# A change to a kernel

A Trainium2 kernel in Tile for eight cores. Each change is traced through the code before it is run; then its result is given, and at the end why.

## The inputs

From the reference program:

~~~python
kernel_name = 'mk_seq_preln_d1_jaxref_r8_300691'
~~~

The reference program's inputs, by name, type and shape, before any split over the cores:

~~~text
L0_attn_x: bfloat16 [16, 256, 128]
L0_attn_W_qkv: bfloat16 [128, 384]
L0_attn_ln_gamma: bfloat16 [8]
L0_attn_ln_beta: bfloat16 [8]
L0_attn_W_proj: bfloat16 [128, 128]
L0_attn_b_proj: bfloat16 [128]
L0_ffn_Wqkv: bfloat16 [6, 128, 3072]
L0_ffn_q_scale: bfloat16 [6, 64]
L0_ffn_k_scale: bfloat16 [6, 64]
L0_ffn_Wo: bfloat16 [6, 1024, 128]
L0_ffn_ln_g: bfloat16 [6, 128]
L0_ffn_ln_b: bfloat16 [6, 128]
L0_ffn_W1: bfloat16 [6, 128, 682]
L0_ffn_b1: bfloat16 [6, 682]
L0_ffn_W2: bfloat16 [6, 341, 128]
L0_ffn_b2: bfloat16 [6, 128]
~~~

## The kernel

This version passes the check below. Parts that the changes do not touch are left out, as marked.

~~~python
import re
from contextlib import nullcontext
import numpy as np
import concourse.tile as tile
from concourse import mybir
BF = mybir.dt.bfloat16
F32 = mybir.dt.float32
A = mybir.AluOpType
F = mybir.ActivationFunctionType
LNEXP = "natural_log_exp_and_others"
GELU = "gelu_and_others"
DEPTH = 6
BIAS = 5.829
POOLQ = (3,)
STICK = 1.895
OFF = {
    "ACT:V": -1.54,
    "ACT:Vm": -6.22,
    "ACT:ct": 1.24,
    "ACT:dlg2": -1.58,
    "ACT:ge": 4.75,
    "ACT:lk": 2.06,
    "ACT:lnlg": -5.63,
    "ACT:lnsq": -1.32,
    "ACT:lq": 19.21,
    "ACT:o0l0": -8.06,
    "ACT:o0l1": -1.36,
    "ACT:o0r0": 0.36,
    "ACT:o0r1": 0.09,
    "ACT:q0l1": -7.97,
    "ACT:q0r0": 4.73,
    "ACT:q0r1": -2.06,
    "ACT:q0s1": -0.26,
    "ACT:rawk": 1.57,
    "ACT:rb0": -1.06,
    "ACT:rb1": 2.40,
    "ACT:rec1": -5.50,
    "ACT:rk": -2.15,
    "ACT:rq": 4.35,
    "ACT:vec": 7.26,
    "DVE:O0n": 1.36,
    "DVE:On": 10.84,
    "DVE:W0c": -6.19,
    "DVE:b1e": 0.71,
    "DVE:cen": -7.97,
    "DVE:hh": 11.29,
    "DVE:inv": -6.91,
    "DVE:kr": -3.83,
    "DVE:mine": 9.39,
    "DVE:ones": 2.89,
    "DVE:q0f": 4.18,
    "DVE:q0n0": -8.60,
    "DVE:q0n1": 17.81,
    "DVE:qsbc": -7.61,
    "DVE:qv": 8.28,
    "DVE:rCk": 8.24,
    "DVE:rawk": 2.63,
    "DVE:rawq": -19.84,
    "DVE:s": 4.03,
    "DVE:selb": -11.73,
    "DVE:selr": 1.11,
    "DVE:t": 8.95,
    "DVE:vTb": 1.55,
    "DVE:x1": 1.06,
    "DVE:x1b": -1.12,
    "DVE:xT": -1.16,
    "DVE:xa": 2.20,
    "DVE:xb": 15.10,
    "DVE:xf": 3.95,
    "DVE:xo": -4.96,
    "PE:O0n|Wp": -13.62,
    "PE:P|Vm": 2.10,
    "PE:W0c|z": -1.17,
    "PE:Ws|xs": -0.45,
    "PE:Wv|xs": 1.49,
    "PE:W|vTb": -8.22,
    "PE:W|xn": 2.83,
    "PE:W|z": 9.44,
    "PE:cen|x1b": 1.98,
    "PE:ct|q0s0": -3.55,
    "PE:ct|q0s1": -3.36,
    "PE:ct|vec": -3.94,
    "PE:ct|xin": -1.93,
    "PE:ct|xo": 4.65,
    "PE:k0m|q0f": 2.77,
    "PE:rec0|selr": 2.81,
    "PE:rk|selb": 4.06,
    "PE:rq|selb": -0.38,
    "PE:sqq|wsel": -0.75,
    "POOL:On": -4.58,
    "POOL:Vm": -8.24,
    "POOL:Ws": -6.03,
    "POOL:hh": -2.97,
    "POOL:qr": -1.06,
    "POOL:qsb": 5.20,
    "POOL:rawq": 21.16,
    "POOL:sqq": 1.81,
    "POOL:v": -2.06,
    "POOL:xf": 0.31,
    "SP:W": -0.08,
    "SP:Wo": 0.41,
    "SP:Wp": -11.33,
    "SP:Wv": -18.27,
    "SP:ct": 6.35,
    "SP:kbd": 8.80,
}
PSUM = {"ev": 2, "so": 3, "ho": 1, "tr": 2}
T = 256
DI = 341
CH = ((0, 128), (128, 128), (256, 85))
def input_shard_spec():
    return {"L0_attn_x": (("core_a", "core_b", "hbm"), None, None)}
def _tables():
    half = np.arange(0, 64, 2, dtype=np.float64)
    inv_freq = 1.0 / 10000.0 ** (half / 64)
    t = np.arange(T, dtype=np.float64)
    ang = inv_freq[:, None] * t[None, :]
    base = (half + 0.4 * 64) / (1.4 * 64)
    power = (t - T // 2) / 16
    sc = base[:, None] ** power[None, :]
    c = np.cos(ang)
    tn = np.sin(ang) / c
    perm = np.arange(T).reshape(2, 4, 32).transpose(0, 2, 1).reshape(-1)
    ctab = np.stack([c * sc, (c / sc)[:, perm]], 1) * 1024.0
    ctab = np.tile(ctab, (4, 1, 1)).reshape(128, 2 * T)
    tk = tn[:, perm]
    ttab = np.tile(np.stack([tn, -tn, tk, -tk], 1), (4, 1, 1)).reshape(128, 4 * T)
# ... lines 128 to 137 left out
    onesc = np.stack([np.tile(((np.arange(32) // 8) == cc) * 1.0, (128, 1)) for cc in range(4)], 1).reshape(128, 128)
    parts = dict(ident=ident, hm=hm, bd8=bd8, onesc=onesc, oneh=oneh, mask=mask, ctab=ctab, ttab=ttab)
    off, o = {}, 0
    for k, v in parts.items():
        off[k] = (o, v.shape[1])
        o += v.shape[1]
    return np.concatenate([np.asarray(v, np.float32) for v in parts.values()], 1), off
def _npbf(x):
    import ml_dtypes
    return x.astype(ml_dtypes.bfloat16)
LN_FUNCS = (F.Ln, F.Exp)
BW = {"SP": 0.05, "ACT": 0.05, "POOL": 0.5}
def _side(t):
    out, cur = [], None
    for tok in t.replace("(", " ( ").replace(")", " ) ").split():
        if tok == "(":
            cur = []
        elif tok == ")":
            out.append(cur)
            cur = None
        elif cur is not None:
            cur.append(tok)
        else:
            out.append([tok])
    return out
def _rearrange(arr, pat, **sizes):
    lhs, rhs = (_side(t) for t in pat.split("->"))
    dims = []
    for grp, n in zip(lhs, arr.shape):
        known = 1
        for x in grp:
            known *= sizes.get(x, 1)
        for x in grp:
            if x not in sizes:
                sizes[x] = n // known
        dims += grp
    arr = arr.reshape([sizes[x] for x in dims])
    order = [x for grp in rhs for x in grp]
    arr = arr.transpose([dims.index(x) for x in order])
    return arr.reshape([int(np.prod([sizes[x] for x in grp])) for grp in rhs])
class View:
    def __init__(self, tile_, arr, ops):
        self.tile, self.arr, self.ops = tile_, arr, ops
    @property
    def shape(self):
        return self.arr.shape
    def __getitem__(self, i):
        return View(self.tile, self.arr[i], self.ops + [lambda v: v[i]])
    def rearrange(self, p, **k):
        return View(self.tile, _rearrange(self.arr, p, **k), self.ops + [lambda v: v.rearrange(p, **k)])
    def unsqueeze(self, i):
        return View(self.tile, np.expand_dims(self.arr, i), self.ops + [lambda v: v.unsqueeze(i)])
    def broadcast_to(self, sh):
        return View(self.tile, np.broadcast_to(self.arr, sh), self.ops + [lambda v: v.broadcast_to(sh)])
    def bitcast(self, dt):
        return View(self.tile, self.arr[:, ::2], self.ops + [lambda v: v.bitcast(dt)])
    def real(self):
        v = self.tile.get()
        for f in self.ops:
            v = f(v)
        return v
class Lazy:
    def __init__(self, make, shape, dtype, name):
        self.make, self.shape, self.dtype, self.name, self.t = make, list(shape), dtype, name, None
        self.arr = np.arange(int(np.prod(shape)), dtype=np.int32).reshape(self.shape)
        self.row = int(np.prod(self.shape[1:]))
    def __getitem__(self, i):
        return View(self, self.arr[i], [lambda v: v[i]])
    def get(self):
        if self.t is None:
            self.t = self.make()
        return self.t
class Op:
    __slots__ = ("eng", "fn", "dur", "preds", "succs", "npred", "ready", "prio", "start", "end", "tab", "mark", "bias",
                 "alloc", "mode", "pos", "outn", "strm", "lab", "dma", "idx", "tiles")
class Rec:
    def __init__(self, nc):
        self.nc = nc
        self.ops, self.acc = [], {}
        self.psum, self.rot, self.tag_of = {}, {}, {}
        self.mark, self.bias = None, 0.0
        for name, eng in (("vector", "DVE"), ("scalar", "ACT"), ("tensor", "PE"), ("gpsimd", "POOL"), ("sync", "SP")):
            setattr(self, name, Eng(self, eng, getattr(nc, name)))
    def tile(self, t, tag, bufs, psum):
        name = t.name
        if psum:
            self.psum[name] = tag
        else:
            self.rot.setdefault((tag, bufs), []).append(name)
    @staticmethod
    def region(v):
        a = v.arr
        f = a[0] % v.tile.row
        return v.tile.name, int(a.flat[0]) // v.tile.row, int(a[-1].flat[0]) // v.tile.row + 1, int(f.min()), int(f.max()) + 1
    def add(self, eng, obj, m, a, k):
        aps = [x for x in list(a) + list(k.values()) if isinstance(x, View)]
        out = k["out"] if "out" in k else a[0]
        op = Op()
        op.outn = out.tile.name
        op.idx, op.eng, op.mark, op.bias = len(self.ops), eng, self.mark, self.bias
        self.mark = None
        real = lambda x: x.real() if isinstance(x, View) else x
        op.fn = lambda: getattr(obj, m)(*[real(x) for x in a], **{n: real(x) for n, x in k.items()})
        op.preds, op.succs, op.tiles = {}, [], set()
        op.tab = op.alloc = op.mode = op.dma = None
        strip = lambda t: re.sub(r"_\d+_\d+$|\d+$", "", t)
        if eng == "PE":
            use = sorted(x.tile.name for x in aps if x.tile.name not in self.psum)
            op.lab = f"PE:{strip(use[0])}|{strip(use[-1])}"
        else:
            op.lab = f"{eng}:{strip(out.tile.name)}"
        free = int(np.prod(out.shape[1:]))
        isps = lambda x: x.tile.name in self.psum
        anyps = any(isps(x) for x in aps)
        if m == "dma_start":
            op.dur = BW[eng]
            n = int(np.prod(out.shape)) * 2
            op.dma = n / 180e3 if "kbd" in out.tile.name else n / 330e3
        elif eng == "PE":
            kk, mm = a[1].shape[0], a[1].shape[-1]
            q = lambda v: 32 if v <= 32 else 64 if v <= 64 else 128
            op.mode = (q(kk), q(mm))
            op.dur = free / 2400 + 0.003
            r0, c0 = self.region(a[1])[1] // 32, self.region(out)[1] // 32
            op.pos = [(r0 + i) * 4 + c0 + j for i in range(op.mode[0] // 32) for j in range(op.mode[1] // 32)]
        elif eng == "ACT":
            op.dur = (0.051 if isps(a[1]) else 0.092) + free / 1200
            if any(isinstance(k.get(x), View) for x in ("bias", "scale")):
                op.dur += 0.093
            f = a[2]
            op.tab = "G" if f == F.Gelu else "L" if f in LN_FUNCS else None
        elif eng == "DVE":
            bf = all(x.tile.dtype == BF for x in aps) and not anyps
            sp = 1.0
            if bf and m == "tensor_tensor":
                sp = 2.0
            elif bf and m in ("tensor_copy", "tensor_scalar", "memset"):
                sp = 4.0
            elif m == "reciprocal":
                sp = 0.125
            op.dur = 0.065 + free / 960 / sp
        else:
            op.dur = 0.03 + free / 1200 if m == "memset" else 0.09 + 2 * free / 1000
        for x in aps:
            wr = x is out
            name, p0, p1, f0, f1 = self.region(x)
            op.tiles.add(name)
            lst = self.acc.setdefault(name, [])
            for (q0, q1, g0, g1, o, w) in lst:
                if (wr or w) and o is not op and p0 < q1 and q0 < p1 and (
                        (f0 < g1 and g0 < f1) or (wr and w and name in self.psum)):
                    self.edge(o, op, raw=w)
            lst.append((p0, p1, f0, f1, op, wr))
            if name in self.psum and len(lst) == 1:
                op.alloc = name
            elif name in self.psum and lst[0][4] is not op:
                self.edge(lst[0][4], op, raw=False)
        self.ops.append(op)
        return op
    def edge(self, a, b, raw=True):
        if a.dma is not None:
            lat = ("d", 0)
        elif a.eng == b.eng:
            lat = 0.0 if a.eng == "PE" or not raw else 0.13
        else:
            lat = 0.18
        cur = b.preds.get(a.idx)
        if cur is None or (isinstance(cur, float) and (isinstance(lat, tuple) or lat > cur)):
            b.preds[a.idx] = lat
    def schedule(self):
        ops = self.ops
        for (tag, bufs), names in self.rot.items():
            for i in range(bufs, len(names)):
                prev = self.acc.get(names[i - bufs], [])
                nxt = self.acc.get(names[i], [])
                if not nxt:
                    continue
                for x in prev:
                    for y in nxt:
                        if x[4] is not y[4] and (y[5] or y is nxt[0]):
                            self.edge(x[4], y[4], raw=False)
        for o, nx in zip(ops, ops[1:]):
            o.succs = []
            if o.mark == "mask":
                for p, lat in nx.preds.items():
                    if p != o.idx:
                        o.preds.setdefault(p, lat)
        ops[-1].succs = []
        for o in ops:
            o.npred = len(o.preds)
            for p, lat in o.preds.items():
                ops[p].succs.append((o, lat))
        full = lambda o, lat: (2.3 + o.dma) if isinstance(lat, tuple) else lat
        indeg = [o.npred for o in ops]
        order = [o for o in ops if o.npred == 0]
        for o in order:
            for s2, _ in o.succs:
                indeg[s2.idx] -= 1
                if indeg[s2.idx] == 0:
                    order.append(s2)
        assert len(order) == len(ops)
        for o in reversed(order):
            o.prio = o.dur + max([full(o, lat) + s2.prio for s2, lat in o.succs], default=0.0)
        for o in ops:
            o.prio += o.bias + OFF.get(o.lab, 0.0)
            o.ready = 0.0
        left = {}
        for o in ops:
            for t in o.tiles:
                if t in self.psum:
                    left[t] = left.get(t, 0) + 1
        slots = {tag: [0.0] * n for tag, n in PSUM.items()}
        tend = {}
        avail = {e: [] for e in ("DVE", "ACT", "PE", "POOL", "SP")}
        free = {e: 0.0 for e in avail}
        for o in ops:
            if o.npred == 0:
                avail[o.eng].append(o)
        rem = [o.npred for o in ops]
        table, gleft, dmafree = "L", 0, 1.0
        lastmode = None
        posfree = [0.0] * 16
        out = []
        n = 0
        INF = 1e18
        while n < len(ops):
            best = None
            for e, lst in avail.items():
                t_e, cand = INF, None
                for o in lst:
                    r = o.ready
                    if o.alloc is not None:
                        sl = slots[self.psum[o.alloc]]
                        r = max(r, min(sl)) if sl else INF
                    if o.tab is not None and table == "G" and o.tab == "L":
                        r = INF
                    if table == "G" and o.alloc is not None and o.mark != "pf" and self.psum[o.alloc] == "so":
                        r = INF
                    if o.tab == "G" and table == "L":
                        r = max(r, free[e]) + 1.28
                    r = max(r, free[e])
                    if r < t_e - 0.03 or (cand is not None and r < t_e + 0.03 and o.prio > cand.prio):
                        t_e, cand = min(r, t_e) if cand is not None and r >= t_e else r, o
                if cand is not None and (best is None or t_e < best[0]):
                    best = (t_e, e)
            assert best is not None and best[0] < INF, "no runnable op"
            t_e, e = best
            cand, cr = None, 0
            for o in avail[e]:
                r = o.ready
                if o.alloc is not None:
                    sl = slots[self.psum[o.alloc]]
                    r = max(r, min(sl)) if sl else INF
                if o.tab == "L" and table == "G":
                    r = INF
                if table == "G" and o.alloc is not None and o.mark != "pf" and self.psum[o.alloc] == "so":
                    r = INF
                pr = o.prio + (STICK if e == "PE" and o.mode == lastmode else 0.0)
                if r <= t_e + 0.03 and (cand is None or pr > cp):
                    cand, cr, cp = o, r, pr
            if cand is None:
                for o in avail[e]:
                    if o.tab == "G" and table == "L":
                        cand, cr = o, o.ready
            o = cand
            avail[e].remove(o)
            start = max(free[e], cr)
            if o.tab == "G" and table == "L":
                out.append((start, len(out), "G"))
                start = max(start, free[e]) + 1.28
                table, gleft = "G", 3
            if e == "PE":
                if lastmode is not None and lastmode != o.mode:
                    start = max([start] + posfree) + 0.1
                lastmode = o.mode
                start = max([start] + [posfree[i] for i in o.pos])
                for i in o.pos:
                    posfree[i] = start + o.dur
            o.start, o.end = start, start + o.dur
            out.append((start, len(out), o))
            if o.tab == "G":
                gleft -= 1
                if gleft == 0:
                    out.append((o.end, len(out), "L"))
                    table = "L"
                    o_end2 = o.end + 1.28
                else:
                    o_end2 = o.end
            elif o.mark == "pregelu" and slots["so"]:
                out.append((o.end, len(out), "G"))
                table, gleft = "G", 3
                o_end2 = o.end + 1.28
            else:
                o_end2 = o.end
            if e == "PE":
                o_end2 = start + 0.026
            free[e] = o_end2
            n += 1
            done = o.end
            if o.dma is not None:
                st = max(o.end + 1.3, dmafree)
                dmafree = st + o.dma
                done = dmafree + 0.9
            if o.alloc is not None:
                sl = slots[self.psum[o.alloc]]
                sl.remove(min(sl))
            for t in o.tiles:
                if t in self.psum:
                    left[t] -= 1
                    tend[t] = max(tend.get(t, 0.0), done)
                    if left[t] == 0:
                        slots[self.psum[t]].append(tend[t] + 0.18)
            for s2, lat in o.succs:
                s2.ready = max(s2.ready, done + (0.0 if isinstance(lat, tuple) else lat))
                rem[s2.idx] -= 1
                if rem[s2.idx] == 0:
                    avail[s2.eng].append(s2)
        out.sort(key=lambda x: (x[0], x[1]))
        return [x[2] for x in out], max(o.end for o in ops)
    def emit(self, tc):
        order, est = self.schedule()
        self.est = est
        with tc.manual_schedule():
            self.nc.scalar.preload_act_table_set(LNEXP)
            for o in order:
                if o == "G":
                    self.nc.scalar.preload_act_table_set(GELU)
                elif o == "L":
                    self.nc.scalar.preload_act_table_set(LNEXP)
                else:
                    o.fn()
class Eng:
    def __init__(self, rec, eng, obj):
        self._r, self._e, self._o = rec, eng, obj
    def __getattr__(self, m):
        return lambda *a, **k: self._r.add(self._e, self._o, m, a, k)
class K:
    def __init__(self, tc, ins, outs):
        self.tc, self.ins, self.outs = tc, ins, outs
        self.nc = Rec(tc.nc)
    def ps(self, tag="tr", shape=(128, 512), dt=F32):
        self.n = getattr(self, "n", 0) + 1
        nm = f"ps{self.n}"
        t = Lazy(lambda: self.pp.tile(list(shape), dt, name=nm, tag=tag, bufs=PSUM[tag]), shape, dt, nm)
        self.nc.tile(t, tag, PSUM[tag], True)
        return t
    SHARE = dict(q0l0="fa", q0l1="fa", q0r0="fb", q0r1="fb", lnlg="fa", lnrs="fb", lk="fa", lq="fa", dlg="fa",
                 o0l0="fa", o0l1="fa", o0r0="fb", o0r1="fb", lnsq="ba", q0s0="ba", q0s1="ba", q0n0="bb", q0n1="bb",
                 xb="bc", z="bd", x1b="bc", q0f="bd2", xn="bc", O0n="bd", xo="bc", xn0="fb",
                 P="sqk", rb0="sqq", rb1="kr")
    TWO = ("fa", "fb", "ba", "bb", "bc", "xs", "xf", "v", "dlg2")
    def w(self, b, name, shape, dt=BF):
        self.n = getattr(self, "n", 0) + 1
        tag = self.SHARE.get(name, name)
        bufs = 2 if tag in self.TWO else 1
        sh, nm = [128] + list(shape), f"{name}_{b}_{self.n}"
        t = Lazy(lambda: self.wp.tile(sh, dt, name=nm, tag=f"{tag}_{b}", bufs=bufs), sh, dt, nm)
        self.nc.tile(t, f"{tag}_{b}", bufs, False)
        return t
    def lt(self, shape, dt, name, tag, bufs=2):
        t = Lazy(lambda: self.lp.tile(list(shape), dt, name=name, tag=tag, bufs=bufs), shape, dt, name)
        self.nc.tile(t, "lp" + tag, bufs, False)
        return t
    def tile(self, shape, dt, name):
        return Lazy(lambda: self.cp.tile(list(shape), dt, name=name), shape, dt, name)
    def hp(self, n=0):
        return nullcontext()
    def setup(self):
        nc, ins = self.nc, self.ins
# ... lines 507 to 511 left out
        self.xin = self.tile([128, 4, 128], BF, name="xin")
        vec0 = self.tile([32, 128], BF, name="vec0")
        vec = self.tile([96, 128], BF, name="vec")
        nc.vector.memset(vec0[:], 0.0)
        nc.vector.memset(vec[:], 0.0)
        nc.sync.dma_start(out=self.xin[:], in_=x[:, :, :].rearrange("b (t p) c -> p (b t) c", p=128))
        ct = self.tile([128, tab.shape[1]], BF, name="ct")
        a0 = off["oneh"][0]
        nc.scalar.dma_start(out=ct[:, 0:a0], in_=dt[:, 0:a0])
        self.W0 = self.tile([128, 384], BF, name="W0")
        nc.sync.dma_start(out=self.W0[:], in_=ins["L0_attn_W_qkv"][:, :])
# ... lines 523 to 526 left out
        self.Wp0 = self.tile([128, 128], BF, name="Wp0")
        nc.sync.dma_start(out=self.Wp0[:], in_=ins["L0_attn_W_proj"][:, :])
        self.c = {k: ct[:, o : o + n] for k, (o, n) in off.items()}
        self.tabs = (ct, dt, a0)
        self.vi = {}
        r = 0
        def put(name, n, src, cols=(0, 128)):
            nonlocal r
            self.vi[name] = r
            g.dma_start(out=vec[r : r + n, cols[0] : cols[1]], in_=src)
            r += n
        self.vi["qs"] = r
        for qk, key in enumerate(("L0_ffn_q_scale", "L0_ffn_k_scale")):
            g.dma_start(out=vec[r : r + 12, :].rearrange("a (q p) -> a q p", q=4),
                        in_=ins[key][:, :].rearrange("l (h p) -> (l h) p", h=2).unsqueeze(1).broadcast_to((12, 4, 32)))
            r += 12
        qsb = self.tile([128, 2, 6, 64], BF, name="qsb")
        for qk, key in enumerate(("L0_ffn_q_scale", "L0_ffn_k_scale")):
            g.dma_start(out=qsb[:, qk], in_=ins[key][:, :].unsqueeze(0).broadcast_to((128, 6, 64)))
        put("lng", 6, ins["L0_ffn_ln_g"][:, :])
        put("lnb", 6, ins["L0_ffn_ln_b"][:, :])
        for ag in range(2):
            for c, (o, n) in enumerate(CH):
                put(f"b1_{ag}{c}", 6, ins["L0_ffn_b1"][:, ag * DI + o : ag * DI + o + n], (0, n))
        self.vec, self.nv, self.qraw, self.vec0 = vec, r, qsb, vec0
        cen = self.tile([128, 128], BF, name="cen")
        ones = self.tile([128, 128], BF, name="ones")
        nc.vector.memset(ones[:], 1.0 / 128)
        nc.vector.tensor_scalar(cen[:], self.c["ident"], 1.0 / 128, None, A.subtract)
        self.c["cen"], self.c["ones"], self.c["seld"] = cen[:], ones[:], self.c["oneh"]
        W0c = self.tile([128, 2, 16, 8], BF, name="W0c")
        self.W0c = W0c
        src = self.W0[:, 0:256].rearrange("p (h d) -> p h d", d=8)
        s0 = self.tile([128, 32], F32, name="s0")
        nc.vector.tensor_reduce(s0[:], src, axis=mybir.AxisListType.X, op=A.add)
        nc.vector.tensor_scalar(s0[:], s0[:], 0.125, None, A.mult)
        nc.vector.tensor_tensor(W0c[:].rearrange("p a h d -> p (a h) d"), src,
                                s0[:].unsqueeze(2).broadcast_to((128, 32, 8)), A.subtract)
        self.hmf = self.tile([128, 4], F32, name="hmf")
        nc.vector.tensor_copy(self.hmf[:], self.c["hm"])
        self.kbd, self.Vm, self.On, self.hh, self.acc = [], [], [], [], []
        for b in range(2):
            vm = self.tile([128, 2, 4, 128], BF, name=f"Vm{b}")
            g.memset(vm[:].rearrange("p a b c -> p (a b c)").bitcast(F32), 0.0)
            self.Vm.append(vm)
        for b in range(2):
            kb = self.tile([128, 4, 2, 2, 4, 128], BF, name=f"kbd{b}")
            g.memset(kb[:].rearrange("p a b c d e -> p (a b c d e)").bitcast(F32), 0.0)
            self.kbd.append(kb)
            on = self.tile([128, 4, 2, 258], BF, name=f"On{b}")
            g.memset(on[:, :, :, ::257], 0.0)
            self.On.append(on)
            hh = self.tile([128, 3, 258], BF, name=f"hh{b}")
            g.memset(hh[:, :, ::257], 0.0)
            g.memset(hh[64:96, 2, 1:257], 1.0)
            self.hh.append(hh)
        self.L = {}
    def setup1(self):
        nc, cp = self.nc, self.cp
        pv = self.ps()
        nc.tensor.matmul(pv[:, 0:32], self.vec0[:], self.c["ident"][0:32, 0:32], start=True, stop=True)
        self.v0 = self.tile([128, 4], F32, name="v0")
        nc.vector.tensor_copy(self.v0[:], pv[:, 0:4])
    def setup2(self):
        nc, cp = self.nc, self.cp
        nv = self.nv
        ct, dt, a0 = self.tabs
        nc.sync.dma_start(out=ct[:, a0:], in_=dt[:, a0:])
        pv = self.ps()
        nc.tensor.matmul(pv[:, 0:nv], self.vec[0:nv, :], self.c["ident"][0:nv, 0:nv], start=True, stop=True)
        self.vT = self.tile([128, nv], F32, name="vT")
        nc.vector.tensor_copy(self.vT[:], pv[:, 0:nv])
        self.vTb = self.tile([128, nv], BF, name="vTb")
        nc.vector.tensor_copy(self.vTb[:], pv[:, 0:nv])
        selb = self.tile([128, 4, 4, 32], BF, name="selb")
        selr = self.tile([128, 4, 2, 2, 64], BF, name="selr")
        idv = self.c["ident"].rearrange("p (j c x) -> p c j x", c=2, j=2)
        nc.vector.tensor_copy(selb[:], self.c["ident"].rearrange("p (g x) -> p g x", g=4)[:, :, 0:4].unsqueeze(3)
                              .broadcast_to((128, 4, 4, 32)))
        for j in range(2):
            nc.vector.tensor_copy(selr[:, :, j], idv[:, :, j, 0:4].rearrange("p c r -> p r c").unsqueeze(3)
                                  .broadcast_to((128, 4, 2, 64)))
        self.c["selb"] = selb[:].rearrange("p a b c -> p (a b c)")
        self.c["selr"] = selr[:].rearrange("p a b c d -> p (a b c d)")
    def setup3(self):
        nc, cp = self.nc, self.cp
        q0 = self.vi["qs"]
        qv = self.tile([128, 24], F32, name="qv")
        t1 = self.tile([128, 24], F32, name="t1")
        nc.vector.tensor_tensor(t1[:], self.vT[:, q0 : q0 + 24], self.vT[:, q0 : q0 + 24], A.mult)
        nc.vector.tensor_scalar(t1[:], t1[:], 1e-24, 2e-12, A.is_lt, A.mult)
        nc.vector.tensor_tensor(qv[:], self.vT[:, q0 : q0 + 24], t1[:], A.add)
        nc.vector.scalar_tensor_tensor(qv[:], qv[:], 2.0**-20, qv[:], A.mult, A.mult)
        inv = self.tile([128, 24], F32, name="inv")
        nc.vector.reciprocal(inv[:], qv[:])
        self.wsel = self.tile([128, 24, 32], BF, name="wsel")
        nc.vector.tensor_tensor(self.wsel[:], self.c["oneh"].unsqueeze(1).broadcast_to((128, 24, 32)),
                                inv[:].unsqueeze(2).broadcast_to((128, 24, 32)), A.mult)
        t2 = self.tile([128, 768], F32, name="t2")
# ... lines 626 to 628 left out
        self.qsb = self.tile([128, 2, 6, 2, 32], BF, name="qsbc")
        nc.vector.tensor_tensor(self.qsb[:].rearrange("p a b c d -> p (a b c d)"), qf, t2[:], A.add)
    def load_layer(self, l):
        nc, ins = self.nc, self.ins
        n = lambda s: f"{s}{l}"
        W = self.lt([128, 2048], BF, n("W"), "W", 1)
# ... lines 635 to 650 left out
    def prep_layer(self, l):
        nc = self.nc
        n = lambda s: f"{s}{l}"
        L = self.L[l]
        W, W1 = L["W"], L["W1"]
        Ws = self.lt([128, 2, 4, 2, 4, 32], BF, n("Ws"), "Ws")
        for qk in (1, 0):
            for h in range(2):
                nc.gpsimd.tensor_tensor(
                    Ws[:, qk, :, h],
                    W[:, qk * 1024 : qk * 1024 + 1024].rearrange("p (g r h d) -> p g r h d", g=4, r=4, h=2)[:, :, :, h],
                    self.qsb[:, qk, l, h].unsqueeze(1).unsqueeze(1).broadcast_to((128, 4, 4, 32)), A.mult)
        b1 = self.lt([128, 6], F32, n("b1e"), "b1e")
        pb = self.ps()
        for ag in range(2):
            for c, (o, k) in enumerate(CH):
                nc.tensor.matmul(pb[0:k, ag * 3 + c : ag * 3 + c + 1], W1[:, ag * DI + o : ag * DI + o + k],
                                 self.vTb[:, self.vi["lnb"] + l : self.vi["lnb"] + l + 1], start=True, stop=True)
        vi = self.vi["b1_00"] + l
        bv = b1[:].rearrange("p (a c) -> p a c", a=2)
        pbv = pb[:, 0:6].rearrange("p (a c) -> p a c", a=2)
        vv = self.vT[:, vi : vi + 31 : 6].rearrange("p (a c) -> p a c", a=2)
        nc.vector.tensor_tensor(bv[:, :, 0:2], pbv[:, :, 0:2], vv[:, :, 0:2], A.add)
        nc.vector.tensor_tensor(bv[0:85, :, 2], pbv[0:85, :, 2], vv[0:85, :, 2], A.add)
        L["Ws"], L["b1"] = Ws, b1
    def act(self, out, in_, f, **kw):
        return self.nc.scalar.activation(out, in_, f, **kw)
    def ln(self, b, xb, out, g=None):
        nc = self.nc
        xc = self.ps("ho")
        nc.tensor.matmul(xc[:, 0:T], self.c["cen"], xb, start=True, stop=True)
        sq = self.w(b, "lnsq", [T])
        self.act(sq[:], xc[:, 0:T], F.Square)
        va = self.ps()
        nc.tensor.matmul(va[:, 0:T], self.c["ones"], sq[:], start=True, stop=True)
        lg = self.w(b, "lnlg", [T], F32)
        self.act(lg[:], va[:, 0:T], F.Ln, bias=1e-5)
        rs = self.w(b, "lnrs", [T], F32)
        if g is not None:
            nc.mark = "pregelu"
        self.act(rs[:], lg[:], F.Exp, scale=-0.5)
        if g is None:
            out(xc[:, 0:T], rs[:])
        else:
            nc.vector.scalar_tensor_tensor(out, xc[:, 0:T], g, rs[:], A.mult, A.mult)
    def attn0(self, b):
        nc, c = self.nc, self.c
        px = self.ps(dt=BF, shape=(128, 1024))
        for t in range(2):
            nc.tensor.transpose(px[:, 128 * t : 128 * t + 128], self.xin[:, 2 * b + t, :], c["ident"])
        xT = self.w(b, "xT", [T], F32)
        nc.vector.tensor_copy(xT[:], px[:, 0:T])
        xb = self.w(b, "xb", [T])
        nc.vector.tensor_copy(xb[:], px[:, 0:T])
        z = self.w(b, "z", [T])
        self.ln(b, xb[:], lambda xc, rs: nc.vector.tensor_tensor(z[:], xc, rs, A.mult))
        yield
        gam = self.v0[:, 0:1]
        bet = self.v0[:, 1:2]
        qn = []
        for qk in range(2):
            pq = self.ps("so")
            nc.tensor.matmul(pq[:, 0:T], self.W0c[:, qk].rearrange("p h d -> p (h d)"), z[:], start=True, stop=True)
            sq = self.w(b, f"q0s{qk}", [T])
            self.act(sq[:], pq[:, 0:T], F.Square)
            pv = self.ps()
            nc.tensor.matmul(pv[:, 0:T], c["bd8"], sq[:], start=True, stop=True)
            lg = self.w(b, f"q0l{qk}", [T], F32)
            self.act(lg[:], pv[:, 0:T], F.Ln, bias=1e-5)
            rs = self.w(b, f"q0r{qk}", [T], F32)
            self.act(rs[:], lg[:], F.Exp, scale=-0.5)
            q = self.w(b, f"q0n{qk}", [T])
            nc.vector.scalar_tensor_tensor(q[:], pq[:, 0:T], gam, rs[:], A.mult, A.mult)
            qn.append(q)
        q = self.w(b, "q0f", [T])
        nc.vector.tensor_scalar(q[:], qn[0][:], bet, None, A.add)
        km = self.w(b, "k0m", [4, T])
        hmf = self.hmf
        for cc in range(4):
            nc.vector.tensor_scalar(km[:, cc], qn[1][:], bet, hmf[:, cc : cc + 1], A.add, A.mult)
        Vm = self.Vm[b]
        for w2 in range(2):
            pv = self.ps("ev")
            nc.tensor.matmul(pv[:, 0:128], z[:, 128 * w2 : 128 * w2 + 128], self.W0[:, 256:384], start=True, stop=True)
            for cc in range(4):
# ... lines 736 to 739 left out
        P = self.w(b, "P", [4, 4, 2, 64])
        for Rp in range(2):
            S = [self.ps("so") for _ in range(2)]
            for cc in range(4):
                for w2 in range(2):
                    for u in range(2):
                        for Ri in range(2):
                            R = 2 * Rp + Ri
# ... lines 748 to 754 left out
        O = [self.ps("so") for _ in range(2)]
# ... lines 756 to 765 left out
        On = self.w(b, "O0n", [2, 2, 64])
# ... lines 767 to 781 left out
        xf = self.w(b, "xf", [T + 1], F32)
        xs = self.w(b, "xs", [T + 1])
        nc.gpsimd.memset(xf[0:64, T : T + 1], 0.0)
        nc.gpsimd.memset(xf[64:128, 0:1], 0.0)
        def skew(xc, rs):
            nc.vector.tensor_tensor(xf[0:64, 0:T], xc[0:64, :], rs[0:64, :], A.mult)
            nc.vector.tensor_tensor(xf[64:128, 1 : T + 1], xc[64:128, :], rs[64:128, :], A.mult)
            nc.vector.tensor_copy(xs[:], xf[:])
# ... lines 790 to 792 left out
    def layer(self, b, l):
        nc, c = self.nc, self.c
        L = self.L[l]
        xs = self.xs[b]
# ... lines 797 to 801 left out
        kr = self.w(b, "kr", [4, 2, T])
        def rawp(qk):
            for g in range(4):
                pq = self.ps("ev")
                for h in range(2):
                    o = pq[:, h * T : h * T + T]
                    nc.tensor.matmul(o if qk == 0 else o.rearrange("p (v a w) -> p v a w", v=2, w=4),
                                     L["Ws"][:, qk, g, h].rearrange("p r d -> p (r d)"), x0 if qk == 0 else xp,
                                     start=True, stop=True)
                self.act(raw[qk][:, g].rearrange("p h t -> p (h t)"), pq[:], F.Copy)
                eng = nc.vector if qk == 1 else nc.gpsimd
                r2 = raw[qk][:, g].rearrange("p h t -> p (h t)")
                eng.tensor_tensor(sq[qk][:, g].rearrange("p h t -> p (h t)"), r2, r2, A.mult)
# ... lines 815 to 829 left out
                        nc.tensor.matmul(pr[:, gi * T : gi * T + T], c["selb"][:, 128 * g : 128 * g + 128], rr[:],
                                         start=True, stop=True)
# ... lines 832 to 834 left out
        qr = self.w(b, "qr", [4, 2, T])
# ... lines 836 to 865 left out
        V = self.w(b, "V", [8, 4, 64])
        Wv = L["Wv"][:].rearrange("p (g r d) -> p r g d", g=4, r=4)
        for w2 in range(4):
            pv = self.ps("ev")
# ... lines 870 to 884 left out
        P = self.w(b, "P", [4, 8, 64])
        for g in range(4):
            S = self.ps("so")
# ... lines 888 to 898 left out
        On = self.On[b]
        for j in range(2):
# ... lines 901 to 913 left out
            for rp in range(2):
                pr = self.ps("ev")
                for ri in range(2):
                    r = 2 * rp + ri
                    nc.tensor.matmul(pr[:, ri * T : ri * T + T], c["selr"][js, 128 * (2 * r + j) : 128 * (2 * r + j) + 128],
                                     rec[js], start=True, stop=True)
                self.act(rb[:, 2 * rp : 2 * rp + 2], pr[:].rearrange("p (r t) -> p r t", r=2), F.Copy)
                O = [self.ps("so") for _ in range(2)]
# ... lines 922 to 949 left out
        hh = self.hh[b]
# ... lines 951 to 953 left out
                p = self.ps("so")
# ... lines 955 to 971 left out
        xf = self.w(b, "xf", [T + 1], F32)
        nc.vector.tensor_tensor(xf[:], y2[:, 0 : T + 1], xa[:], A.add)
        self.xf[b], self.xs[b] = xf, xsn
        yield
    def fin(self, b):
        nc = self.nc
        xo = self.w(b, "xo", [T])
        xf, x1 = self.xf[b], self.x1[b]
        nc.vector.tensor_tensor(xo[0:64, :], xf[0:64, 0:T], x1[0:64, :], A.add)
        nc.vector.tensor_tensor(xo[64:128, :], xf[64:128, 1 : T + 1], x1[64:128, :], A.add)
        for t in range(2):
            pt = self.ps(dt=BF, shape=(128, 1024))
            nc.tensor.transpose(pt[:, 0:128], xo[:, t::2], self.c["ident"])
            nc.vector.tensor_copy(self.mine[:, b, t], pt[:, 0:128])
        yield
# ... lines 987 to 1016 left out
    def run(self):
        tc, nc = self.tc, self.nc
        with tc.sbuf_pool(name="cp", bufs=1) as self.cp, tc.sbuf_pool(name="lp", bufs=2) as self.lp, \
                tc.sbuf_pool(name="wp", bufs=1) as self.wp, tc.psum_pool(name="pp", bufs=6) as self.pp:
            self.mine = self.tile([128, 2, 2, 128], BF, name="mine")
# ... lines 1022 to 1037 left out
def kernel(tc: tile.TileContext, ins: dict, outs: list) -> None:
    K(tc, ins, outs).run()
~~~

## The check

Each version is built for the chip and then run in the instruction-level simulator with its race detector on. The run must end, and the outputs must be finite and agree with the reference within bounds. A version can fail by a data race, a semaphore race, a deadlock, NaN or inf, wrong values, a read of memory that it has not written, or a refusal by the build. The simulator fills memory that was never written with NaN and refuses most reads of bytes that still belong to an earlier tile. Tile gives a tile its slot at its first write; tiles of one tag take their slots in the order in which the code first writes them, while other ready work may be reordered; a deadlock over slots is found when the kernel is built. The race detector takes semaphore waits and drains, with what follows from them, as order. Queue order serves between TensorE's matmuls and transposes, except in the row-tile case below; on another engine it does not order a compute instruction's write after an earlier compute instruction's read, whatever the distance. It also counts as data races, when nothing orders them, two engines on one PSUM bank and 32-partition quadrant, reads included; two matmuls from different row tiles of one tiling mode into one bank and quadrant; and two Pool instructions in which different Q7 cores both read or both write the same 16 partitions, the cores being counted from each operand's start partition. A wait on an engine's compute instruction covers its earlier compute instructions. Most reads of SBUF or PSUM bytes last written under another tensor's name are refused, padding included.

## Change 1, to the kernel above

~~~diff
--- before.py
+++ after.py
@@ -11,100 +11,119 @@
 GELU = "gelu_and_others"
 DEPTH = 6
 BIAS = 5.829
+PHASE = 0.0
 POOLQ = (3,)
 STICK = 1.895
 OFF = {
-    "ACT:V": -1.54,
-    "ACT:Vm": -6.22,
-    "ACT:ct": 1.24,
-    "ACT:dlg2": -1.58,
+    "ACT:P": -6.96,
+    "ACT:V": -7.23,
+    "ACT:Vm": 4.03,
+    "ACT:ct": -4.56,
+    "ACT:dlg2": 2.89,
     "ACT:ge": 4.75,
     "ACT:lk": 2.06,
-    "ACT:lnlg": -5.63,
-    "ACT:lnsq": -1.32,
+    "ACT:lnlg": -4.64,
+    "ACT:lnsq": 0.92,
     "ACT:lq": 19.21,
     "ACT:o0l0": -8.06,
     "ACT:o0l1": -1.36,
-    "ACT:o0r0": 0.36,
+    "ACT:o0r0": 0.67,
     "ACT:o0r1": 0.09,
-    "ACT:q0l1": -7.97,
-    "ACT:q0r0": 4.73,
-    "ACT:q0r1": -2.06,
+    "ACT:q0l1": -8.81,
+    "ACT:q0r0": 13.61,
+    "ACT:q0r1": -2.78,
+    "ACT:q0s0": -0.05,
     "ACT:q0s1": -0.26,
     "ACT:rawk": 1.57,
     "ACT:rb0": -1.06,
     "ACT:rb1": 2.40,
-    "ACT:rec1": -5.50,
-    "ACT:rk": -2.15,
+    "ACT:rec0": 2.52,
+    "ACT:rec1": -4.32,
+    "ACT:rk": -3.10,
     "ACT:rq": 4.35,
-    "ACT:vec": 7.26,
+    "ACT:vec": 3.26,
     "DVE:O0n": 1.36,
-    "DVE:On": 10.84,
-    "DVE:W0c": -6.19,
-    "DVE:b1e": 0.71,
-    "DVE:cen": -7.97,
+    "DVE:On": 11.11,
+    "DVE:W0c": -3.51,
+    "DVE:b1e": -19.59,
+    "DVE:cen": -13.03,
     "DVE:hh": 11.29,
-    "DVE:inv": -6.91,
-    "DVE:kr": -3.83,
+    "DVE:hmf": 12.96,
+    "DVE:inv": -13.73,
+    "DVE:k0m": 4.61,
+    "DVE:kr": -5.71,
     "DVE:mine": 9.39,
     "DVE:ones": 2.89,
-    "DVE:q0f": 4.18,
-    "DVE:q0n0": -8.60,
+    "DVE:q0f": 9.44,
+    "DVE:q0n0": -8.35,
     "DVE:q0n1": 17.81,
+    "DVE:qr": 5.42,
     "DVE:qsbc": -7.61,
-    "DVE:qv": 8.28,
+    "DVE:qv": 1.44,
     "DVE:rCk": 8.24,
-    "DVE:rawk": 2.63,
-    "DVE:rawq": -19.84,
-    "DVE:s": 4.03,
-    "DVE:selb": -11.73,
-    "DVE:selr": 1.11,
-    "DVE:t": 8.95,
+    "DVE:rawk": -0.67,
+    "DVE:rawq": -18.50,
+    "DVE:s": 12.99,
+    "DVE:selb": 0.83,
+    "DVE:selr": -1.76,
+    "DVE:t": 8.54,
+    "DVE:v": 9.02,
+    "DVE:vT": 5.58,
     "DVE:vTb": 1.55,
+    "DVE:wsel": -0.74,
+    "DVE:wu": -0.77,
     "DVE:x1": 1.06,
     "DVE:x1b": -1.12,
-    "DVE:xT": -1.16,
+    "DVE:xT": 3.00,
     "DVE:xa": 2.20,
-    "DVE:xb": 15.10,
+    "DVE:xb": 0.79,
     "DVE:xf": 3.95,
     "DVE:xo": -4.96,
+    "DVE:z": -2.40,
     "PE:O0n|Wp": -13.62,
     "PE:P|Vm": 2.10,
-    "PE:W0c|z": -1.17,
-    "PE:Ws|xs": -0.45,
+    "PE:W0c|z": 4.44,
+    "PE:Ws|xs": -1.32,
     "PE:Wv|xs": 1.49,
-    "PE:W|vTb": -8.22,
+    "PE:W|vTb": -7.13,
     "PE:W|xn": 2.83,
-    "PE:W|z": 9.44,
+    "PE:W|z": 8.07,
     "PE:cen|x1b": 1.98,
-    "PE:ct|q0s0": -3.55,
+    "PE:cen|xb": -0.36,
+    "PE:cen|xs": -3.09,
+    "PE:ct|q0s0": -7.89,
     "PE:ct|q0s1": -3.36,
-    "PE:ct|vec": -3.94,
-    "PE:ct|xin": -1.93,
-    "PE:ct|xo": 4.65,
+    "PE:ct|vec": -5.92,
+    "PE:ct|xin": 1.43,
+    "PE:ct|xo": 0.87,
     "PE:k0m|q0f": 2.77,
-    "PE:rec0|selr": 2.81,
-    "PE:rk|selb": 4.06,
-    "PE:rq|selb": -0.38,
+    "PE:rec0|selr": 2.28,
+    "PE:rk|selb": 8.49,
+    "PE:rq|selb": 0.32,
     "PE:sqq|wsel": -0.75,
-    "POOL:On": -4.58,
+    "POOL:On": -0.12,
     "POOL:Vm": -8.24,
     "POOL:Ws": -6.03,
-    "POOL:hh": -2.97,
+    "POOL:hh": -8.98,
+    "POOL:kbd": -6.55,
     "POOL:qr": -1.06,
-    "POOL:qsb": 5.20,
+    "POOL:qsb": 3.30,
     "POOL:rawq": 21.16,
-    "POOL:sqq": 1.81,
+    "POOL:sqq": 8.79,
     "POOL:v": -2.06,
-    "POOL:xf": 0.31,
-    "SP:W": -0.08,
+    "POOL:vec": -5.07,
+    "POOL:xf": -2.63,
+    "SP:W": -3.45,
     "SP:Wo": 0.41,
-    "SP:Wp": -11.33,
+    "SP:Wp": -8.07,
     "SP:Wv": -18.27,
     "SP:ct": 6.35,
     "SP:kbd": 8.80,
+    "SP:xin": 6.64,
 }
-PSUM = {"ev": 2, "so": 3, "ho": 1, "tr": 2}
+PSUM = {"ev": 2, "so": 3, "tr": 2, "wu": 1}
+TICK, WARM = 3.4133, 3060
+GAP = 0.2
 T = 256
 DI = 341
 CH = ((0, 128), (128, 128), (256, 85))
@@ -209,13 +228,13 @@
         return self.t
 class Op:
     __slots__ = ("eng", "fn", "dur", "preds", "succs", "npred", "ready", "prio", "start", "end", "tab", "mark", "bias",
-                 "alloc", "mode", "pos", "outn", "strm", "lab", "dma", "idx", "tiles")
+                 "alloc", "mode", "pos", "outn", "strm", "lab", "cols", "roww", "dma", "idx", "tiles")
 class Rec:
     def __init__(self, nc):
         self.nc = nc
         self.ops, self.acc = [], {}
         self.psum, self.rot, self.tag_of = {}, {}, {}
-        self.mark, self.bias = None, 0.0
+        self.mark, self.bias, self.warm = None, 0.0, None
         for name, eng in (("vector", "DVE"), ("scalar", "ACT"), ("tensor", "PE"), ("gpsimd", "POOL"), ("sync", "SP")):
             setattr(self, name, Eng(self, eng, getattr(nc, name)))
     def tile(self, t, tag, bufs, psum):
@@ -258,6 +277,8 @@
             q = lambda v: 32 if v <= 32 else 64 if v <= 64 else 128
             op.mode = (q(kk), q(mm))
             op.dur = free / 2400 + 0.003
+            op.cols = free
+            op.roww = kk / 128
             r0, c0 = self.region(a[1])[1] // 32, self.region(out)[1] // 32
             op.pos = [(r0 + i) * 4 + c0 + j for i in range(op.mode[0] // 32) for j in range(op.mode[1] // 32)]
         elif eng == "ACT":
@@ -276,6 +297,8 @@
             elif m == "reciprocal":
                 sp = 0.125
             op.dur = 0.065 + free / 960 / sp
+            if m == "scalar_tensor_tensor" and isinstance(a[2], View):
+                op.dur += 0.065
         else:
             op.dur = 0.03 + free / 1200 if m == "memset" else 0.09 + 2 * free / 1000
         for x in aps:
@@ -340,13 +363,14 @@
             o.prio = o.dur + max([full(o, lat) + s2.prio for s2, lat in o.succs], default=0.0)
         for o in ops:
             o.prio += o.bias + OFF.get(o.lab, 0.0)
-            o.ready = 0.0
+            o.ready = o.end = 0.0
         left = {}
         for o in ops:
             for t in o.tiles:
                 if t in self.psum:
                     left[t] = left.get(t, 0) + 1
         slots = {tag: [0.0] * n for tag, n in PSUM.items()}
+        assert self.warm is None or self.warm[0].tile.name in self.acc
         tend = {}
         avail = {e: [] for e in ("DVE", "ACT", "PE", "POOL", "SP")}
         free = {e: 0.0 for e in avail}
@@ -357,6 +381,11 @@
         table, gleft, dmafree = "L", 0, 1.0
         lastmode = None
         posfree = [0.0] * 16
+        cols = {}
+        def pe_rate(k):
+            if cols.get(k - 1, 0) < WARM:
+                return 1.2
+            return 1.95 if cols.get(k - 2, 0) >= WARM else 2.4
         out = []
         n = 0
         INF = 1e18
@@ -406,14 +435,40 @@
                 out.append((start, len(out), "G"))
                 start = max(start, free[e]) + 1.28
                 table, gleft = "G", 3
+            dur = o.dur
             if e == "PE":
+                t = max([free[e]] + posfree)
+                if self.warm is not None:
+                    t = max(t, self.acc[self.warm[0].tile.name][0][4].end + 0.3)
+                while start - t > GAP and self.warm is not None:
+                    n_ = int(min(512, (start - t - 0.05) * 1900)) // 32 * 32
+                    if n_ < 64:
+                        break
+                    k = int((t + PHASE) / TICK)
+                    if cols.get(k, 0) > WARM + 300:
+                        nt = (k + 1) * TICK - PHASE + 0.01
+                        if nt >= start:
+                            break
+                        t = nt
+                        continue
+                    rate = pe_rate(k)
+                    out.append((t, len(out), n_))
+                    cols[k] = cols.get(k, 0) + n_
+                    t += n_ / rate / 1000
+                    free[e] = t
+                    posfree = [t] * 16
+                    lastmode = (128, 128)
+                start = max(start, free[e])
                 if lastmode is not None and lastmode != o.mode:
                     start = max([start] + posfree) + 0.1
                 lastmode = o.mode
                 start = max([start] + [posfree[i] for i in o.pos])
+                k = int((start + PHASE) / TICK)
+                dur = o.cols / pe_rate(k) / 1000 + 0.003
+                cols[k] = cols.get(k, 0) + o.cols * o.roww
                 for i in o.pos:
-                    posfree[i] = start + o.dur
-            o.start, o.end = start, start + o.dur
+                    posfree[i] = start + dur
+            o.start, o.end = start, start + dur
             out.append((start, len(out), o))
             if o.tab == "G":
                 gleft -= 1
@@ -462,6 +517,9 @@
             for o in order:
                 if o == "G":
                     self.nc.scalar.preload_act_table_set(GELU)
+                elif isinstance(o, int):
+                    w, ps = self.warm[0].real(), self.warm[1].real()
+                    self.nc.tensor.matmul(ps[:, 0:o], w[:, 0:128], w[:, 0:o], start=True, stop=True)
                 elif o == "L":
                     self.nc.scalar.preload_act_table_set(LNEXP)
                 else:
@@ -564,6 +622,9 @@
                                 s0[:].unsqueeze(2).broadcast_to((128, 32, 8)), A.subtract)
         self.hmf = self.tile([128, 4], F32, name="hmf")
         nc.vector.tensor_copy(self.hmf[:], self.c["hm"])
+        wu = self.tile([128, 512], BF, "wu")
+        nc.vector.memset(wu[:], 0.0)
+        self.nc.warm = (wu[:], self.ps("wu")[:])
         self.kbd, self.Vm, self.On, self.hh, self.acc = [], [], [], [], []
         for b in range(2):
             vm = self.tile([128, 2, 4, 128], BF, name=f"Vm{b}")
@@ -677,7 +738,7 @@
         return self.nc.scalar.activation(out, in_, f, **kw)
     def ln(self, b, xb, out, g=None):
         nc = self.nc
-        xc = self.ps("ho")
+        xc = self.ps("so")
         nc.tensor.matmul(xc[:, 0:T], self.c["cen"], xb, start=True, stop=True)
         sq = self.w(b, "lnsq", [T])
         self.act(sq[:], xc[:, 0:T], F.Square)
~~~

### Trace

1. The hunks, in order:
   - Constants: `PHASE`, `TICK`, `WARM` and `GAP` are new, and many `OFF` priorities change. `PSUM` loses "ho" (1) and gains "wu" (1).
   - `Op` gains slots `cols` and `roww`. `Rec` gains `warm`.
   - `Rec.add`: PE ops store columns and a row weight. A DVE `scalar_tensor_tensor` with a tensor scalar gets a longer estimate.
   - `schedule`: `o.end` starts at 0.0, an assert on the warm tile is added, and integers are put into `out` to fill PE gaps. PE durations depend on a clock estimate.
   - `emit`: an integer becomes a matmul of `wu` with itself into the "wu" PSUM tile.
   - `setup`: SBUF tile `wu` [128, 512] BF, memset on DVE, and `self.nc.warm`.
   - `ln`: `xc` moves from tag "ho" to tag "so".

2. PSUM space. Each `ps` tile is [128, 512] F32 = 2048 bytes, or [128, 1024] BF = 2048 bytes, so one bank. Before: 2 + 3 + 1 + 2 = 8. After: 2 + 3 + 2 + 1 = 8. The Trainium skill gives 8 banks per partition. The SBUF growth is 512 × 2 = 1024 bytes per partition; the total cannot be formed from the printed lines.

3. Does anything still name "ho"? `self.ps(tag)` reads `PSUM[tag]`, so a leftover use would be a KeyError. The printed calls use "tr" by default, "so", "ev" and "wu"; only `ln` used "ho". The bodies of rmsp, rotp, stream and parts of attn0 are left out, so this is closed for printed lines only.

4. New tile plumbing. `self.tile([128, 512], BF, "wu")` matches the signature `(shape, dtype, name)`. `wu[:]` is a `View`, so the recorded memset enters `Rec.acc["wu"]`, and the assert finds it. `K.acc` is a different attribute on a different object. The PSUM name is `ps{n}`, so it does not collide with "wu". `slots` gets `"wu": [0.0]`, which no recorded op asks for.

5. Can a warm matmul be emitted before the memset of `wu`? The bound is `self.acc[...][0][4].end + 0.3`, and `end` is 0.0 until the memset is scheduled; an unscheduled memset would allow t = 0.3.
   - The loop takes the engine with the smallest `t_e`. The memset has no predecessors and is in `avail["DVE"]` at 0.
   - At time 0 DVE has only memsets and similar dependency-free work: about 0.065 + 512/960/4 = 0.20 µs for `wu`. The other printed ones are `vec0`, `vec` and `ones`, about 0.1 µs each.
   - The first PE op needs `xin` or `vec0` together with `ct`, all from DMA or downstream of it. Its ready time is at least the 1.3 + 0.9 latency in the model, with `dmafree` starting at 1.0.
   - DVE's `t_e` therefore stays below PE's until the memset is placed; its low priority can only defer it behind other dependency-free DVE work.
   - The memset then has its real end before PE is handled, and t ≥ end + 0.3. The sort by start puts it first.
   
   Closed on the printed input dependencies.

6. Legality of the warm matmul. `n_` is `min(512, ...) // 32 * 32`, at least 64 and at most 512. The stationary operand is w[:, 0:128], bf16 on 128 partitions; the moving one is w[:, 0:n_], bf16; the output is ps[:, 0:n_], F32, at most 2048 bytes in one bank. All bytes of `wu` were written under that name. `start=True` overwrites and clears bits in that bank only, and no accumulation group lives there.

7. Races on the new accesses. `wu` has one DVE write, then PE reads, which Tile orders by semaphore. The "wu" bank is touched by PE alone: no evacuation by ACT or DVE, so no two engines meet there. Successive writes are full 128×128 tiles, not different row tiles, and the Trainium skill states that matmuls start and complete in program order. Zeros times zeros are finite, and nothing reads them.

8. Types in `emit`. `out` now holds `Op`, "G", "L" or `int`. `n_` is `int(...) // 32 * 32`, a plain int. An int is not "G", and is caught before the "L" test. `real()` yields indexable views, allocated on first use.

9. Does the filler loop end?
   - First trip, for example t = 0.6, start = 4: n_ = min(512, 6365) = 512, k = 0, rate 1.2, t moves by 0.427.
   - Middle: once `cols[k]` exceeds 3360, t jumps to the next tick plus 0.01, or the loop breaks.
   - Last: the gap is at most 0.2, or n_ < 64 breaks.
   
   Each pass increases t. `start = max(start, free[e])` keeps the real op after the fillers. Delayed starts never precede `cr`, so dependencies and slot times still hold after sorting.

10. `xc` in "so": can three slots lock up? `xc` lives from the `cen` matmul to the `out` consumer. Its chain is Square, the `ones` matmul into "tr", Ln, Exp and DVE. It needs no second "so" slot while held. A stream is at `ln` or at its S/O pairs, and by data dependence the O pairs precede the following `ln`. With two batches and three slots, an `xc` holder always drains; two pair holders with one slot each leave a third for one of them. Closed for the printed allocations.

11. Does the GELU gate add a cycle? Under table "G", "so" allocations not marked "pf" are barred, and L-table ops are barred.
    - `pregelu` switches early only if `slots["so"]` is nonempty, so one slot remains for the GELU matmuls, and the batch's own `xc` is released by a DVE `scalar_tensor_tensor`, which needs no table.
    - The other batch may hold an `xc` waiting on Ln, but with one slot free plus the own `xc` coming back, the three GELUs can run in turn, after which "L" returns.
    - If no slot is free at `pregelu`, the switch waits until a G op is chosen, and L ops can still drain holders.
    
    The "pf" marking and the release of `p` are in left-out lines. What is printed shows no cycle, and the emission follows the simulated slot order.

12. Do changed priorities reorder hazards? `prio` only chooses among ops whose recorded predecessors are done; `Rec.add` edges cover overlapping SBUF regions and same-tile PSUM writes, with conservative bounds on strided views. Tile adds semaphores in emitted order. The F32 `bitcast` view drops the last bf16 column from the region, but printed memsets through it overlap any wider later write anyway. Values do not depend on the new duration estimates.

13. Weighing. No certain fault appears. The riskiest new access is the warm matmul's read of `wu`, closed by the memset's early readiness together with `.end + 0.3`. The next is `xc` sharing "so", where a lock would show at build time; the draining chain and the `slots["so"]` guard close it. The remaining doubt lies in unseen uses of "ho" and unseen slot holders. The forecast is a pass.

Verdict before the run: it passes the check (chance of passing: 86 in 100).

### Result

The version passed the check.

## Why change 1 passed

A near version read memory that it had not written, or went out of bounds:

~~~text
concourse.bass_interp.WorkerFailure: Worker process crashed during simulation: 1 (exit code 1), 2 (exit code 1), 3 (exit code 1), 4 (exit code 1), 5 (exit code 1), 6 (exit code 1), 7 (exit code 1), 8 (exit code 1)
Worker 1 raised RuntimeError: Attempt to read data for sbuf tensor wu_117 (id: 10) accessed memory that's uninitialized
(The other workers' errors are in this exception's `raised`, and on stderr.)
~~~

From that version to this one:

~~~diff
--- before.py
+++ after.py
@@ -364,5 +364,5 @@
         for o in ops:
             o.prio += o.bias + OFF.get(o.lab, 0.0)
-            o.ready = 0.0
+            o.ready = o.end = 0.0
         left = {}
         for o in ops:
@@ -439,4 +439,6 @@
             if e == "PE":
                 t = max([free[e]] + posfree)
+                if self.warm is not None:
+                    t = max(t, self.acc[self.warm[0].tile.name][0][4].end + 0.3)
                 while start - t > GAP and self.warm is not None:
                     n_ = int(min(512, (start - t - 0.05) * 1900)) // 32 * 32
~~~

The place most likely to break is the read of `wu` by the added matmuls. They are not recorded ops: the schedule puts only an integer into `out`, and `emit` turns it into `self.nc.tensor.matmul(ps[:, 0:o], w[:, 0:128], w[:, 0:o], ...)`. So no edge in `preds` ties them to `nc.vector.memset(wu[:], 0.0)`. Only the modelled start time, by which `out` is sorted, puts the memset first.

The near version computed `t = max([free[e]] + posfree)`, which is 0.0 before the first PE op. Its fillers could therefore sort before the memset and be emitted first. A matmul emitted before the write has nothing to depend on, and the simulator stopped at "sbuf tensor wu_117 ... accessed memory that's uninitialized".

This version adds `t = max(t, self.acc[self.warm[0].tile.name][0][4].end + 0.3)`. The first access of `wu` is its memset, so fillers sort after it, and Tile then sees write before read. The `o.end = 0.0` half gives the slot a value should PE be handled before the memset; alone it would not order anything. What makes the bound real is that the memset has no recorded input and is placed near time 0, before any PE op whose operands come through DMA. The rule, that in the simulator a plain matmul may not read unwritten SBUF bytes, comes from the message.

On a chip. No chip run of this version is shown, and a pass in the simulator leaves that open.

The trace in hindsight. Step 5 decided it: it asked whether a filler can precede the memset and closed that with `.end + 0.3` plus the memset's early readiness. It also saw that an unscheduled memset would leave t = 0.3.

Step 10 lists too few holders when it says "A stream is at `ln` or at its S/O pairs": the printed `pq = self.ps("so")` in `attn0` and `p = self.ps("so")` after `hh = self.hh[b]` hold "so" slots too. The printed chain of `pq` needs no second "so" slot before its DVE consumer releases it; the release of `p` is in left-out lines.

Step 11 goes further than the printed lines. It says "`slots["so"]` is nonempty, so one slot remains for the GELU matmuls". A nonempty list shows a slot that no tile holds when the pregelu op is placed, and from then on the printed gate keeps it from "so" allocations not marked "pf". But the marking of the GELU matmuls is in left-out lines, as the step itself notes, so the guarantee is neither shown nor refuted.

Steps 3, 10 and 11 rested partly on left-out lines. The pass settles these doubts for this build: no leftover "ho" use fails, and no lock over "so" appears.

To carry over. When a change emits instructions outside the recorded dependency graph, check that the emission order itself puts the write of their operand first, including the case where the writer has not been scheduled when the bound is read.
